# A change to a kernel

A Trainium2 kernel in raw Bass. Each change is traced through the code before it is run; then its result is given, and at the end why.

## The inputs

From the reference program:

~~~python
kernel_name = 'mk_adaln_ffn_d2_seqx_r8_3db213'
~~~

The reference program's inputs, by name, type and shape:

~~~text
x: float32 [128, 32, 256]
itok_B_0_7: int32 [128]
fside_8xS_0: float32 [8, 32]
itok_B_0_6: int32 [128]
L0_cond_weights: float32 [8, 32, 32]
L0_ffn_gate_w: float32 [8, 256]
L0_ffn_w1: float32 [8, 176, 256]
L0_ffn_w2: float32 [8, 256, 176]
L0_ffn_w3: float32 [8, 176, 256]
L0_ffn_sw1: float32 [352, 256]
L0_ffn_sw2: float32 [256, 352]
L0_ffn_sw3: float32 [352, 256]
L1_cond_W: float32 [256, 256]
L1_cond_A: float32 [8, 16, 256]
L1_cond_Bm: float32 [8, 256, 16]
L1_cond_scalings: float32 [8]
L1_ffn_w_gating: float32 [2, 256, 1024]
L1_ffn_w_linear: float32 [1024, 256]
~~~

## The kernel

This version passes the check below. Parts that the changes do not touch are left out, as marked.

~~~python
from contextlib import ExitStack
import numpy as np
import concourse.bass as bass
from concourse import mybir
F32 = mybir.dt.float32
F32R = mybir.dt.float32r
BF16 = mybir.dt.bfloat16
F8 = mybir.dt.float8e4
I32 = mybir.dt.int32
ALU = mybir.AluOpType
ACT = mybir.ActivationFunctionType
AX = mybir.AxisListType
P = 128
BATCH, CH, D = 128, 32, 256
TOK = BATCH * CH
TILES = TOK // P
GT = 4
GTOK = GT * P
GROUPS = TILES // GT
BPT = P // CH
E, INNER = 8, 176
SHARED = 2 * INNER
HALF = INNER // 2
SC = 118
SCH = [(0, SC), (SC, SC), (2 * SC, SHARED - 2 * SC)]
KC = D // P
HID = 1024
HC = HID // P
SLOT_TILES = 2 * TILES + E
PAIRS = SLOT_TILES // 2
QUADS = SLOT_TILES // 4
W_STEPS = QUADS - 2
TAIL = 2 * TILES
TROW = 34
C_ID, C_LOW, C_BLK, C_CH, C_N16, C_PART, C_DESC, C_EXCL, C_J = 0, 128, 256, 260, 261, 262, 264, 272, 336
C_PACK = C_J + SLOT_TILES
C_DUMP = C_PACK + SLOT_TILES
C_COLS = C_DUMP + E
FP8_MAX = 240.0
COND = ((0, 1), (2, 4))
def adaln_ffn(nc, ids, consts, table, x, gate, sw13, sw2, rw13, rw2, l1w, scal, wgate, wlin, out, slots_in, slots_out):
    x_t = x.rearrange("(g j p) f -> g p j f", j=GT, p=P)
    out_t = out.rearrange("(g j p) f -> g p j f", j=GT, p=P)
    sin_t = slots_in[0:SLOT_TILES * P].rearrange("(i j p) f -> i p j f", j=2, p=P)
# ... lines 45 to 47 left out
    with ctx:
        base = [(nc.sbuf_base + 63) // 64 * 64]
        def at(name, shape, dt, place=None):
            place = base if place is None else place
            size = int(np.prod(shape[1:])) * mybir.dt.size(dt)
            t = nc.alloc_sbuf_tensor_at(name, shape, dt, offset=place[0])
            place[0] += (size + 63) // 64 * 64
            return t
        def sem(name):
            return ctx.enter_context(nc.semaphore(name))
        def psum(name, shape, dt=F32):
            return ctx.enter_context(nc.psum_tensor(name, shape, dt))
        cst = at("cst", [P, C_COLS], F32)
# ... lines 61 to 66 left out
        amask = at("amask", [P, BATCH], F32)
# ... lines 68 to 76 left out
        xt = at("xt", [P, TILES, D], F32)
        ring_at = base[0]
# ... lines 79 to 102 left out
        wl8 = at("wl8", [P, HC, D], F8, pc)
        assert pc[0] <= top_at, (pc[0], top_at)
        pa = [ring_at]
        idi = at("idi", [P, 2, BATCH], I32, pa)
        idf = at("idf", [P, 2, BATCH], F32, pa)
        sel = at("sel", [P, TILES, BPT], F32, pa)
        subj = at("subj", [P, TILES], F32, pa)
        rowi = at("rowi", [P, TILES], I32, pa)
        wrow = at("wrow", [P, TILES, TROW], F32, pa)
        gatew = at("gatew", [P, KC, E], F32, pa)
        scl = at("scl", [P, 1], F32, pa)
        bd = at("bd", [P, GT, BPT, CH], F32, pa)
        xtr = at("xtr", [P, 2, GT, D], F32, pa)
        xtT = at("xtT", [P, GT, KC, P], F32, pa)
        routing_at = pa[0]
        swst = at("swst", [P, KC * 2 * SHARED], F32, pa)
        sw2st = at("sw2st", [SC, 3 * D], F32, pa)
        px = [pc[0]]
# ... lines 121 to 128 left out
        hidden_s = hidden("", ps_)
        assert ps_[0] <= routing_at, (ps_[0], routing_at)
        pl = [rings_at]
        hidden_late = hidden("_late", pl)
# ... lines 133 to 169 left out
        xm = at("xm", [P, 2, GT, D], F32, q)
# ... lines 171 to 179 left out
        act8 = at("act8", [P, HC, GTOK], F8, q)
        ob = at("ob", [P, GT, D], BF16, q)
        fin = at("fin", [P, 2, GT, D], F32, q)
        assert q[0] <= after_routed
        bank = [psum(f"bank{i}", [P, 512]) for i in range(8)]
        S = {}
        def s(name):
            if name not in S:
                S[name] = sem(name)
            return S[name]
        for name in ("ids_in const_in gate_in sw_in x_ready rows_ready zeroed c_link c_prep rowi_ready bd_ready "
                     "cond_done xt_ready T_done xtT_ready logit_psum logit_kept "
                     "m_sub m_exp r_ob r_rank r_link r_slots r_pads r_expert sw_hi sw_split scattered "
                     "xs_in xs_T xs_hi xs_split g_done u_done sil_ready h_ready hh_ready hs_split z_done z_added "
                     "rw_in rw_hi rw_split "
                     "xr_T xr_hi xr_split up_done silr_ready hr_ready hr_T hr_hi hr_split y_done y_kept "
                     "l1_in l1_hi l1_ready y_stored "
                     "comb_a comb_done xm_T xm_hi xm_split xa_done xa_m xa_hi xa_split H_done h8_ready "
                     "gate_done up2_done gel_ready ff1_ready act_ready act8_ready down_done ob_ready fin_ready").split():
            s(name)
        x_in = [sem(f"x_in{g}") for g in range(GROUPS)]
        w_in = [sem(f"w_in{g}") for g in range(GROUPS)]
        xt_kept = [sem(f"xt_kept{k}") for k in range(2)]
        xg_in = [sem(f"xg_in{k}") for k in range(2)]
        y_out = [sem(f"y_out{k}") for k in range(2)]
        yg_in = [sem(f"yg_in{k}") for k in range(2)]
        o_out = [sem(f"o_out{k}") for k in range(2)]
        ident = cst[:, C_ID:C_ID + P]
        block = ctx.enter_context(nc.Block())
        @block.sync
        def _(sp):
            sp.dma_start(cst[:, :], consts).then_inc(s("const_in"), 16)
            sp.dma_start(idi[:, :, :], ids.partition_broadcast(P)).then_inc(s("ids_in"), 16)
            for g in range(GROUPS):
                if g == 2:
                    sp.wait_ge(w_in[0], 16 * GT)
                sp.dma_start(xres[:, g * GT:(g + 1) * GT, :], x_t[g]).then_inc(x_in[g], 16)
                if g == 0:
                    sp.dma_start(gatew[:, :, :], gate).then_inc(s("gate_in"), 16)
                    sp.dma_start(scl[:, :], scal).then_inc(s("gate_in"), 16)
                if g == 2:
                    sp.dma_start(swst[:, :], sw13).then_inc(s("sw_in"), 16)
                    sp.dma_start(sw2st[:, :], sw2).then_inc(s("sw_in"), 16)
            for g in range(GROUPS):
                sp.wait_ge(x_in[g], 16)
                sp.sem_inc(s("x_ready"), 1)
            sp.wait_ge(s("c_prep"), 3)
            sp.dma_start(tail, zero[:, :].unsqueeze(1).broadcast_to([P, SLOT_TILES - TAIL, D])).then_inc(s("zeroed"), 16)
            with sp.Fori(0, GROUPS // 2) as half:
                for k in range(2):
                    i = half * 2 + k
                    sp.wait_ge(s("xt_ready"), i * GT + GT)
                    sp.dma_start(xt[:, bass.ds(i * GT, GT), :], xtr[:, k]).then_inc(xt_kept[k], 16)
            sp.wait_ge(xt_kept[0], 16 * GROUPS // 2)
            sp.dma_start(xs[:, :, :], xt[:, 0:GT, :]).then_inc(s("xs_in"), 16)
            sp.wait_ge(xt_kept[1], 16 * GROUPS // 2)
            sp.dma_start(w13raw[:, :, :].rearrange("p a f -> p (a f)"), rw13.rearrange("p a f -> p (a f)")).then_inc(s("rw_in"), 16)
            sp.dma_start(w2raw[:, :, :].rearrange("p a f -> p (a f)"), rw2.rearrange("p a f -> p (a f)")).then_inc(s("rw_in"), 16)
            with sp.Fori(1, GROUPS) as i:
                sp.wait_ge(s("xs_T"), i)
                sp.dma_start(xs[:, :, :], xt[:, bass.ds(i * GT, GT), :]).then_inc(s("xs_in"), 16)
            sp.wait_ge(s("scattered"), 16 * (2 * TILES + E))
            sp.wait_ge(s("xs_in"), 16 * GROUPS)
            sp.dma_start(xg[:, 0], sin_t[0]).then_inc(xg_in[0], 16)
            sp.dma_start(xg[:, 1], sin_t[1]).then_inc(xg_in[1], 16)
            sp.dma_start(l1st[:, :, :], l1w).then_inc(s("l1_in"), 16)
            for k in range(2):
                sp.wait_ge(s("xr_T"), k + 1)
                sp.dma_start(xg[:, k], sin_t[k + 2]).then_inc(xg_in[k], 16)
            with sp.Fori(1, PAIRS // 2 - 1) as half:
                i = half * 2
                for k in range(2):
                    sp.wait_ge(s("xr_T"), i + k + 1)
                    sp.dma_start(xg[:, k], sin_t[bass.ds(i + k + 2, 1)].rearrange("a p j f -> p (a j) f")).then_inc(xg_in[k], 16)
                    sp.wait_ge(s("y_kept"), i + k - 1)
                    sp.dma_start(sout_t[bass.ds(i + k - 2, 1)].rearrange("a p j f -> p (a j) f"), yr[:, k].rearrange("p (j f) -> p j f", j=2)).then_inc(y_out[k], 16)
                for st, src, cols in ((wgst, wgate, KC * 2 * HID // W_STEPS), (wlst, wlin, HC * D // W_STEPS)):
                    sp.dma_start(st[:, bass.ds(half * cols - cols, cols)], src[:, bass.ds(half * cols - cols, cols)]
# ... lines 258 to 261 left out
            for k in range(2):
                sp.wait_ge(y_out[k], 16 * PAIRS // 2)
            sp.sem_inc(s("y_stored"), 1)
            with sp.Fori(0, GROUPS // 2) as half:
                i = half * 2
                for k in range(2):
                    sp.wait_ge(s("fin_ready"), (i + k) * 2 + 2)
                    sp.dma_start(out_t[bass.ds(i + k, 1)].rearrange("a p j f -> p (a j) f"), fin[:, k]).then_inc(o_out[k], 16)
            for k in range(2):
                sp.wait_ge(o_out[k], 16 * GROUPS // 2)
        @block.gpsimd
        def _(pool):
            pool.memset(onesc[:, :], 1.0).then_inc(s("c_prep"), 1)
            pool.memset(onesb[:, :], 1.0).then_inc(s("c_prep"), 1)
            pool.memset(zero[:, :], 0.0).then_inc(s("c_prep"), 1)
            pool.wait_ge(s("rowi_ready"), 1)
            for g in range(GROUPS):
                for t in range(g * GT, (g + 1) * GT):
                    pool.indirect_dma_start(out=wrow[:, t, :], out_offset=None, in_=table,
                                            in_offset=bass.IndirectOffsetOnAxis(rowi[:, t:t + 1], 0)).then_inc(w_in[g], 16)
                if g >= 1:
                    pool.wait_ge(w_in[g - 1], 16 * GT)
                    pool.sem_inc(s("rows_ready"), 1)
            pool.wait_ge(w_in[GROUPS - 1], 16 * GT)
            pool.sem_inc(s("rows_ready"), 1)
            pool.wait_ge(s("r_slots"), 1)
            pool.wait_ge(s("zeroed"), 16)
            for k in range(2):
                pool.wait_ge(xt_kept[k], 16 * GROUPS // 2)
            for t in range(TILES):
                for k in range(2):
                    pool.indirect_dma_start(out=slots_in, out_offset=bass.IndirectOffsetOnAxis(slot[:, k, t:t + 1], 0),
                                            in_=xt[:, t, :], in_offset=None).then_inc(s("scattered"), 16)
            pool.wait_ge(s("r_pads"), 1)
            for e in range(E):
                pool.indirect_dma_start(out=slots_in, out_offset=bass.IndirectOffsetOnAxis(padi[:, e:e + 1], 0),
                                        in_=zero[:, :], in_offset=None).then_inc(s("scattered"), 16)
            pool.wait_ge(s("y_stored"), 1)
            def gather(g):
                if g >= 2:
                    pool.wait_ge(s("comb_done"), (g - 1) * GT)
                for j in range(GT):
                    for k, buf in enumerate((ga, gb)):
                        pool.indirect_dma_start(out=buf[:, g % 2, j, :], out_offset=None, in_=slots_out,
                                                in_offset=bass.IndirectOffsetOnAxis(slot[:, k, g * GT + j:g * GT + j + 1], 0)
                                                ).then_inc(yg_in[g % 2], 16)
            def final(g):
                for h in range(2):
                    pool.wait_ge(s("ob_ready"), g * 2 + h + 1)
                    if h == 0 and g >= 2:
                        pool.wait_ge(o_out[g % 2], 16 * (g // 2))
                    pool.tensor_tensor(fin[:, g % 2, 2 * h:2 * h + 2, :].rearrange("p a b -> p (a b)"),
                                       xm[:, g % 2, 2 * h:2 * h + 2, :].rearrange("p a b -> p (a b)"),
                                       ob[:, 2 * h:2 * h + 2, :].rearrange("p a b -> p (a b)"), ALU.add
                                       ).then_inc(s("fin_ready"), 1)
            gather(0)
            gather(1)
            for g in range(GROUPS):
                if g >= 1:
                    final(g - 1)
                if g + 2 < GROUPS:
                    gather(g + 2)
            final(GROUPS - 1)
        @block.scalar
        def _(act):
            def conditioned(i, k):
                if not isinstance(i, int) or i >= 2:
                    act.wait_ge(xt_kept[k], i * 8 - 8 * k)
                    act.wait_ge(s("T_done"), i * 2 - 2)
                for j in range(GT):
                    act.wait_ge(s("cond_done"), i * GT + j // 2 * 2 + 2)
                    act.activation(xtr[:, k, j, :], bank[COND[k][j // 2]][:, (j % 2) * D:(j % 2 + 1) * D], ACT.Identity,
                                   bias=wrow[:, bass.ds(i * GT + j, 1), CH:CH + 1].rearrange("p a b -> p (a b)")
                                   ).then_inc(s("xt_ready"), 1)
            conditioned(0, 0)
            conditioned(1, 1)
# ... lines 338 to 343 left out
            def shared_x_hi(i, first=False):
                act.wait_ge(s("xs_T"), i + 1)
                if not first:
                    act.wait_ge(s("u_done"), i * 3)
                for c in range(KC):
                    act.activation(xsh[:, c, :], bank[4 + c][:, :], ACT.Copy).then_inc(s("xs_hi"), 1)
            def shared_act(i, buffers=hidden_s, first=False):
                sil, hsf, hsh, _ = buffers
                for c, (_, rows) in enumerate(SCH):
                    b = c % 2
                    act.wait_ge(s("g_done"), i * 3 + c + 1)
                    if c >= 2:
                        act.wait_ge(s("h_ready"), i * 3 + c - 1)
                    act.activation(sil[0:rows, b, :], bank[b][0:rows, :], ACT.Silu).then_inc(s("sil_ready"), 1)
                    act.wait_ge(s("h_ready"), i * 3 + c + 1)
                    if c == 0 and not first:
                        act.wait_ge(s("z_done"), i * 2)
                    act.activation(hsh[0:rows, c, :], hsf[0:rows, b, :], ACT.Copy).then_inc(s("hh_ready"), 1)
            def routed_weight_hi(i):
                act.wait_ge(s("rw_in"), 32)
# ... lines 364 to 368 left out
            shared_x_hi(0, True)
            act.wait_ge(s("m_sub"), 1)
            act.activation(r2[:, :, :], r1[:, :, :], ACT.Exp).then_inc(s("m_exp"), 1)
            shared_act(0, first=True)
            shared_x_hi(1)
            routed_weight_hi(0)
            with act.Fori(1, GROUPS - 1) as i:
# ... lines 376 to 441 left out
            def ffn(g, first=False, last=False):
                for c in range(HC):
                    gelu(g, c, first)
                if not last:
                    x_hi(g + 1)
                down_out(g, 0, first)
                if not last:
                    xa_hi(g + 1)
                down_out(g, 1, first)
# ... lines 451 to 457 left out
        def _(dve):
            def stand(g, col):
                if not isinstance(g, int):
                    dve.tensor_copy(spare[:, col:col + 1], cst[:, 0:1])
            links = [0]
            def link(ins):
                links[0] += 1
                ins.then_inc(s("c_link"), 1)
                dve.wait_ge(s("c_link"), links[0])
            dve.wait_ge(s("ids_in"), 16)
            dve.wait_ge(s("const_in"), 16)
            link(dve.tensor_copy(idf[:, :, :], idi[:, :, :]))
            link(dve.tensor_tensor(sel[:, :, :], idf[:, 0, :].rearrange("p (t b) -> p t b", b=BPT),
                                   cst[:, C_BLK:C_BLK + BPT].unsqueeze(1).broadcast_to([P, TILES, BPT]), ALU.mult))
            link(dve.tensor_reduce(subj[:, :], sel[:, :, :], AX.X, ALU.add))
            dve.tensor_scalar(rowi[:, :], subj[:, :], float(CH), cst[:, C_CH:C_CH + 1], ALU.mult, ALU.add
                              ).then_inc(s("rowi_ready"), 1)
            dve.tensor_copy(lowb[:, :], cst[:, C_LOW:C_LOW + P])
            def block_diagonal(i):
                if isinstance(i, int) and i == 0:
                    dve.wait_ge(w_in[0], 16 * GT)
                else:
                    dve.wait_ge(s("rows_ready"), i + 1)
                    dve.wait_ge(s("cond_done"), i * GT)
                dve.tensor_tensor(
                    bd[:, :, :, :], wrow[:, bass.ds(i * GT, GT), 0:CH].unsqueeze(2).broadcast_to([P, GT, BPT, CH]),
                    cst[:, C_BLK:C_BLK + BPT].unsqueeze(1).unsqueeze(3).broadcast_to([P, GT, BPT, CH]), ALU.mult
                    ).then_inc(s("bd_ready"), 1)
            def keep_xT(i, first=False):
                if not first:
                    dve.wait_ge(s("logit_psum"), i)
                for h in range(2):
                    dve.wait_ge(s("T_done"), i * 2 + h + 1)
                    dve.tensor_copy(xtT[:, 2 * h:2 * h + 2].rearrange("p a b c -> p (a b c)"),
                                    bank[6 + h][:, :]).then_inc(s("xtT_ready"), 1)
            def keep_logits(i):
                dve.wait_ge(s("logit_psum"), i + 1)
                dve.tensor_copy(logit[:, bass.ds(i * GT, GT), :].rearrange("p a b -> p (a b)"),
                                bank[3][:, 0:GT * E]).then_inc(s("logit_kept"), 1)
            def keep_xT_logits(i):
                keep_xT(i)
                keep_logits(i - 1)
            block_diagonal(0)
            block_diagonal(1)
            dve.wait_ge(s("gate_in"), 32)
            dve.tensor_scalar(amask[:, :], idf[:, 1, :], cst[:, C_N16:C_N16 + 1], scl[:, 0:1], ALU.is_equal, ALU.mult)
            block_diagonal(2)
            keep_xT(0, True)
            dve.wait_ge(s("sw_in"), 32)
            dve.wait_ge(s("sw_hi"), 1)
            dve.tensor_tensor(sw13l[:, :, :].rearrange("p a b -> p (a b)"), swst[:, :],
# ... lines 509 to 512 left out
                block_diagonal(i + 2)
                keep_xT_logits(i)
            for i in range(GROUPS - 2, GROUPS):
                keep_xT_logits(i)
            keep_logits(GROUPS - 1)
            def shared_x_lo(i):
                for c in range(KC):
                    dve.wait_ge(s("xs_hi"), i * KC + c + 1)
                    dve.tensor_tensor(xsl[:, c, :], bank[4 + c][:, :], xsh[:, c, :].bitcast(F32),
                                      ALU.subtract).then_inc(s("xs_split"), 1)
            def shared_mul(i, chunks=range(3), buffers=hidden_s):
                sil, hsf, hsh, hsl = buffers
                for c in chunks:
                    rows, b = SCH[c][1], c % 2
                    dve.wait_ge(s("sil_ready"), i * 3 + c + 1)
                    dve.wait_ge(s("u_done"), i * 3 + c + 1)
                    dve.tensor_tensor(hsf[0:rows, b, :], sil[0:rows, b, :], bank[2 + b][0:rows, :],
                                      ALU.mult).then_inc(s("h_ready"), 1)
                    dve.wait_ge(s("hh_ready"), i * 3 + c + 1)
                    dve.tensor_tensor(hsl[0:rows, c, :], hsf[0:rows, b, :], hsh[0:rows, c, :].bitcast(F32),
                                      ALU.subtract).then_inc(s("hs_split"), 1)
            def add_shared(i):
                for h in range(2):
                    dve.wait_ge(s("z_done"), i * 2 + h + 1)
                    rows = xres[:, bass.ds(i * GT + 2 * h, 2), :].rearrange("p a b -> p (a b)")
                    dve.tensor_tensor(rows, rows, bank[6 + h][:, :], ALU.add).then_inc(s("z_added"), 1)
            def routed_weight_lo(i):
                dve.wait_ge(s("rw_hi"), i + 1)
# ... lines 541 to 545 left out
            def over_e(v):
                return v.unsqueeze(2).broadcast_to([P, TILES, E])
            desc = cst[:, C_DESC:C_DESC + E].unsqueeze(1).broadcast_to([P, TILES, E])
            dve.wait_ge(s("logit_kept"), GROUPS)
            link(dve.tensor_reduce(s1[:, :], logit[:, :, :], AX.X, ALU.max))
            dve.tensor_tensor(r1[:, :, :], logit[:, :, :], over_e(s1[:, :]), ALU.subtract).then_inc(s("m_sub"), 1)
            shared_x_lo(0)
            dve.wait_ge(s("m_exp"), 1)
            link(dve.tensor_reduce(s2[:, :], r2[:, :, :], AX.X, ALU.add))
            link(dve.reciprocal(s1[:, :], s2[:, :]))
# ... lines 556 to 648 left out
            def combine_a(g, k, j):
                dve.scalar_tensor_tensor(ga[:, k, j, :], ga[:, k, j, :], prob[:, 0, bass.ds(g * GT + j, 1)],
                                         xres[:, bass.ds(g * GT + j, 1), :].rearrange("p a b -> p (a b)"),
                                         ALU.mult, ALU.add).then_inc(s("comb_a"), 1)
            def combine_b(g, k, j):
                dve.wait_ge(s("comb_a"), g * GT + j + 1)
                dve.scalar_tensor_tensor(xm[:, k, j, :], gb[:, k, j, :], prob[:, 1, bass.ds(g * GT + j, 1)],
                                         ga[:, k, j, :], ALU.mult, ALU.add).then_inc(s("comb_done"), 1)
            def gathered(g, k):
                dve.wait_ge(yg_in[k], g * 64 + 128 - 64 * k)
            def x_lo(g):
                for c in range(KC):
                    dve.wait_ge(s("xm_hi"), g * KC + c + 1)
                    dve.tensor_tensor(xml[:, c, :], bank[4 + c][:, :], xmh[:, c, :].bitcast(F32),
                                      ALU.subtract).then_inc(s("xm_split"), 1)
            def xa_mask(g):
                nb = GT * BPT
                dve.wait_ge(s("xa_done"), g + 1)
                dve.tensor_tensor(xaf[:, :].rearrange("p (b c) -> p b c", b=nb), bank[4][:, :].rearrange("p (b c) -> p b c", b=nb),
                                  amask[:, bass.ds(g * nb, nb)].unsqueeze(2).broadcast_to([P, nb, CH]),
                                  ALU.mult).then_inc(s("xa_m"), 1)
            def xa_lo(g):
                dve.wait_ge(s("xa_hi"), g + 1)
# ... lines 672 to 678 left out
            def gated(g, c, first):
# ... lines 680 to 685 left out
                if c >= 1:
                    dve.wait_ge(s("act_ready"), g * HC + c)
                dve.tensor_tensor(actb[:, c % 4, :], gel[:, b, :], ff1[:, b, :], ALU.mult).then_inc(s("act_ready"), 1)
                if c >= 1:
                    to_act8(c - 1)
                if c == HC - 1:
                    dve.wait_ge(s("act_ready"), g * HC + HC)
                    stand(g, 0)
                    to_act8(c)
            def to_act8(c):
                dve.tensor_scalar(act8[:, c, :], actb[:, c % 4, :], FP8_MAX, -FP8_MAX, ALU.min, ALU.max,
                                  saturate=False).then_inc(s("act8_ready"), 1)
            dve.wait_ge(s("y_stored"), 1)
            shared_mul(GROUPS - 1, buffers=hidden_late)
            gathered(0, 0)
            for j in range(GT):
                combine_a(0, 0, j)
            for j in range(GT):
                combine_b(0, 0, j)
            add_shared(GROUPS - 1)
            x_lo(0)
            xa_mask(0)
            xa_lo(0)
            to_h8(0, 0)
            def ffn(g, k, first, last):
                if not last:
                    gathered(g + 1, 1 - k)
                    for j in range(GT):
                        combine_a(g + 1, 1 - k, j)
                for c in range(HC):
                    gated(g, c, first)
                    if last:
                        continue
                    if 1 <= c <= GT:
                        if not first and c % 2 == 1:
                            dve.wait_ge(s("fin_ready"), g * 2 - 1 + c // 2)
                        combine_b(g + 1, 1 - k, c - 1)
                if not last:
                    x_lo(g + 1)
                    xa_mask(g + 1)
                    xa_lo(g + 1)
                    to_h8(g + 1, 1 - k)
            ffn(0, 0, True, False)
            with dve.Fori(0, GROUPS // 2 - 1) as half:
                for k in range(2):
                    ffn(half * 2 + 1 + k, 1 - k, False, False)
            ffn(GROUPS - 1, 1, False, True)
        @block.tensor
        def _(pe):
            def stand(g, bk):
                if not isinstance(g, int):
                    pe.matmul(bank[bk][0:32, 0:2], onesc[:, 0:32], onesc[:, 0:2], start=True, stop=True)
            def three(dst, ah, al, bh, bl, first, last):
                pe.matmul(dst, al, bh, start=first, stop=False, skip_group_check=True)
                pe.matmul(dst, ah, bl, start=False, stop=False, skip_group_check=True)
                return pe.matmul(dst, ah, bh, start=False, stop=last, skip_group_check=True)
            def shared_T(i, first=False):
                pe.wait_ge(s("xs_in"), (i + 1) * 16)
                if not first:
                    pe.wait_ge(s("xs_split"), i * KC)
                for c in range(KC):
                    for j in range(GT):
                        ins = pe.transpose(bank[4 + c][:, j * P:(j + 1) * P], xs[:, j, c * P:(c + 1) * P], ident)
                ins.then_inc(s("xs_T"), 1)
            def condition(i, k):
                pe.wait_ge(s("bd_ready"), i + 1)
                pe.wait_ge(s("x_ready"), i + 1)
                if not isinstance(i, int) or i >= 2:
                    pe.wait_ge(s("xt_ready"), i * GT - GT)
                for j in range(GT):
                    pe.matmul(bank[COND[k][j // 2]][:, (j % 2) * D:(j % 2 + 1) * D], bd[:, j].rearrange("p a b -> p (a b)"),
                              xres[:, bass.ds(i * GT + j, 1), :].rearrange("p a b -> p (a b)"),
                              start=True, stop=True).then_inc(s("cond_done"), 1)
            def transpose_xt(i, k, first=False):
                for h in range(2):
                    pe.wait_ge(s("xt_ready"), i * GT + 2 * h + 2)
                    if not first:
                        pe.wait_ge(s("xtT_ready"), i * 2)
                    for j in range(2 * h, 2 * h + 2):
                        for c in range(KC):
                            col = ((j - 2 * h) * KC + c) * P
                            ins = pe.transpose(bank[6 + h][:, col:col + P], xtr[:, k, j, c * P:(c + 1) * P], ident)
                    ins.then_inc(s("T_done"), 1)
            def router(i, first=False):
                pe.wait_ge(s("gate_in"), 32)
                pe.wait_ge(s("xtT_ready"), i * 2 + 2)
                if not first:
                    pe.wait_ge(s("logit_kept"), i)
                for j in range(GT):
                    for c in range(KC):
                        ins = pe.matmul(bank[3][:, j * E:(j + 1) * E], xtT[:, j, c, :], gatew[:, c, :],
                                        start=(c == 0), stop=(c == KC - 1), skip_group_check=True)
                ins.then_inc(s("logit_psum"), 1)
            condition(0, 0)
# ... lines 780 to 789 left out
                    router(i - 1)
            condition(GROUPS - 1, 1)
            transpose_xt(GROUPS - 2, 0)
            router(GROUPS - 3)
            transpose_xt(GROUPS - 1, 1)
            router(GROUPS - 2)
            shared_T(0, True)
            router(GROUPS - 1)
            def ranks():
                pe.wait_ge(s("r_ob"), 1)
                pe.wait_ge(s("h_ready"), 2)
                hot = ohb[:, :, :].rearrange("p t e -> p (t e)")
                pe.matmul(bank[3][:, 0:TILES * E], lowb[:, :], hot, start=True, stop=False, skip_group_check=True)
                pe.wait_ge(s("c_prep"), 3)
                for d in range(1, TILES):
                    pe.matmul(bank[3][:, d * E:TILES * E], onesb[:, :], hot[:, 0:(TILES - d) * E],
                              start=False, stop=(d == TILES - 1), skip_group_check=True)
                pe.matmul(bank[3][:, TILES * E:TILES * E + E], onesb[:, :], cntb[:, :], start=False, stop=True,
                          skip_group_check=True).then_inc(s("r_rank"), 1)
            def shared_up(i, first=False):
                pe.wait_ge(s("xs_split"), (i + 1) * KC)
                for c, (r0, rows) in enumerate(SCH):
                    for bk, off, done in ((c % 2, 0, "g_done"), (2 + c % 2, SHARED, "u_done")):
                        if c >= 2 or not first:
                            pe.wait_ge(s("sil_ready" if bk < 2 else "h_ready"), i * 3 + (c - 1 if c >= 2 else 0))
                        for k in range(KC):
                            col = off + r0
                            ins = three(bank[bk][0:rows, :], sw13h[:, k, col:col + rows], sw13l[:, k, col:col + rows],
                                        xsh[:, k, :], xsl[:, k, :], k == 0, k == KC - 1)
                        ins.then_inc(s(done), 1)
            def shared_down(i, buffers=hidden_s, first=False):
                _, _, hsh, hsl = buffers
                if not first:
                    pe.wait_ge(s("z_added"), i * 2)
                for c, (_, rows) in enumerate(SCH):
                    pe.wait_ge(s("hs_split"), i * 3 + c + 1)
                    for j in range(GT):
                        ins = three(bank[6 + j // 2][:, (j % 2) * D:(j % 2 + 1) * D],
                                    hsh[0:rows, c, j * P:(j + 1) * P], hsl[0:rows, c, j * P:(j + 1) * P],
                                    sw2h[0:rows, c, :], sw2l[0:rows, c, :], c == 0 and j % 2 == 0, c == 2)
                        if c == 2 and j % 2 == 1:
                            ins.then_inc(s("z_done"), 1)
# ... lines 832 to 908 left out
            def mid_T(g, k, first=False):
                pe.wait_ge(s("comb_done"), (g + 1) * GT)
                if not first:
                    pe.wait_ge(s("h8_ready"), g * KC)
                for c in range(KC):
                    for j in range(GT):
                        ins = pe.transpose(bank[4 + c][:, j * P:(j + 1) * P], xm[:, k, j, c * P:(c + 1) * P], ident)
                ins.then_inc(s("xm_T"), 1)
            def adapters_down(g):
                pe.wait_ge(s("xm_split"), (g + 1) * KC)
                for c in range(KC):
                    ins = three(bank[4][:, :], l1h[:, 2, c * P:(c + 1) * P], l1l[:, 2, c * P:(c + 1) * P],
                                xmh[:, c, :], xml[:, c, :], c == 0, c == KC - 1)
                ins.then_inc(s("xa_done"), 1)
            def linear(g):
                for o in range(KC):
                    if o == 1:
                        pe.wait_ge(s("xa_m"), g + 1)
                    o_at = slice(o * P, (o + 1) * P)
                    for c in range(KC):
                        three(bank[5 - o][:, :], l1h[:, c, o_at], l1l[:, c, o_at], xmh[:, c, :], xml[:, c, :], c == 0, False)
                pe.wait_ge(s("xa_split"), g + 1)
                for o in range(KC):
                    o_at = slice(o * P, (o + 1) * P)
                    three(bank[5 - o][:, :], l1h[:, 3, o_at], l1l[:, 3, o_at], xah[:, :], xal[:, :], False, True
                          ).then_inc(s("H_done"), 1)
            def ffn_up(g, k, c, first):
# ... lines 936 to 938 left out
                if c >= 2 or not first:
                    pe.wait_ge(s("ff1_ready"), g * HC + c - 1)
                stand(g, b)
                for half, bk, done in ((0, b, "gate_done"), (1, 2 + b, "up2_done")):
# ... lines 943 to 946 left out
            def ffn_down(g, half, first):
                if not first:
                    pe.wait_ge(s("ob_ready"), g * 2)
                elif half == 0:
                    pe.wait_ge(s("z_added"), 2 * GROUPS)
                pe.wait_ge(s("act8_ready"), (g + 1) * HC)
                stand(g, 6 + half)
                for j in range(2 * half, 2 * half + 2):
                    for c in range(HC):
                        ins = pe.matmul(bank[6 + j // 2][:, (j % 2) * D:(j % 2 + 1) * D], act8[:, c, j * P:(j + 1) * P],
                                        wl8[:, c, :], start=(c == 0), stop=(c == HC - 1), skip_group_check=True)
                    if j % 2 == 1:
                        ins.then_inc(s("down_done"), 1)
            shared_up(GROUPS - 1)
            pe.wait_ge(s("y_kept"), PAIRS)
            shared_down(GROUPS - 1, hidden_late)
            pe.wait_ge(s("l1_ready"), 2)
            mid_T(0, 0, True)
            adapters_down(0)
            linear(0)
            def ffn(g, k, first=False, last=False):
                for c in range(HC):
                    ffn_up(g, k, c, first)
                if not last:
                    mid_T(g + 1, 1 - k)
                ffn_down(g, 0, first)
                if not last:
                    adapters_down(g + 1)
                    linear(g + 1)
                ffn_down(g, 1, first)
# ... lines 977 to 1000 left out
def kernel(x, itok_B_0_7, fside_8xS_0, itok_B_0_6, L0_cond_weights, L0_ffn_gate_w, L0_ffn_w1, L0_ffn_w2, L0_ffn_w3,
# ... lines 1002 to 1006 left out
    sw2 = np.zeros((3, SC, D), f)
    for c, (r0, rows) in enumerate(SCH):
        sw2[c, :rows] = L0_ffn_sw2.T[r0:r0 + rows]
    table = np.concatenate([L0_cond_weights.reshape(E * CH, CH), fside_8xS_0.reshape(E * CH, 1), np.zeros((E * CH, 1), f)], 1)
    l1w = np.stack([L1_cond_W.T[:P], L1_cond_W.T[P:],
                    np.concatenate([L1_cond_A.reshape(P, D).T[:P], L1_cond_A.reshape(P, D).T[P:]], 1),
                    L1_cond_Bm.transpose(0, 2, 1).reshape(P, D)], 1)
    ins = {
        "ids": np.stack([itok_B_0_7, itok_B_0_6]),
        "consts": _constants(),
        "table": table,
        "x": x.reshape(TOK, D),
# ... lines 1019 to 1030 left out
    for name, a in ins.items():
        a = np.ascontiguousarray(a)
        arrays[f"in_{name}"] = a
        args.append(nc.dram_tensor(f"in_{name}", a.shape, mybir.dt.from_np(a.dtype), kind="ExternalInput").ap())
    out = nc.dram_tensor("out_x", (TOK, D), F32, kind="ExternalOutput").ap()
    slots_in = nc.dram_tensor("slots_in", ((SLOT_TILES + E) * P, D), F32).ap()
    slots_out = nc.dram_tensor("slots_out", (SLOT_TILES * P, D), F32).ap()
# ... lines 1038 to 1041 left out
~~~

## The check

Each version is built for the chip and then run in the instruction-level simulator with its race detector on. The run must end, and the outputs must be finite and agree with the reference within bounds. A version can fail by a data race, a semaphore race, a deadlock, NaN or inf, wrong values, a read of memory that it has not written, or a refusal by the build. The simulator fills memory that was never written with NaN and refuses most reads of bytes that still belong to an earlier tile.

## Change 1, to the kernel above

~~~diff
--- before.py
+++ after.py
@@ -37,8 +37,8 @@
 C_DUMP = C_PACK + SLOT_TILES
 C_COLS = C_DUMP + E
 FP8_MAX = 240.0
-COND = ((0, 1), (2, 4))
-def adaln_ffn(nc, ids, consts, table, x, gate, sw13, sw2, rw13, rw2, l1w, scal, wgate, wlin, out, slots_in, slots_out):
+COND = ((0, 1), (2, 3))
+def adaln_ffn(nc, subjects, adapters, consts, table, x, gate, sw13, sw2, rw13, rw2, l1w, scal, wgate, wlin, out, slots_in, slots_out):
     x_t = x.rearrange("(g j p) f -> g p j f", j=GT, p=P)
     out_t = out.rearrange("(g j p) f -> g p j f", j=GT, p=P)
     sin_t = slots_in[0:SLOT_TILES * P].rearrange("(i j p) f -> i p j f", j=2, p=P)
@@ -103,10 +103,8 @@
         wl8 = at("wl8", [P, HC, D], F8, pc)
         assert pc[0] <= top_at, (pc[0], top_at)
         pa = [ring_at]
-        idi = at("idi", [P, 2, BATCH], I32, pa)
-        idf = at("idf", [P, 2, BATCH], F32, pa)
-        sel = at("sel", [P, TILES, BPT], F32, pa)
-        subj = at("subj", [P, TILES], F32, pa)
+        idi = at("idi", [P, BATCH], I32, pa)
+        subj = at("subj", [P, TILES], I32, pa)
         rowi = at("rowi", [P, TILES], I32, pa)
         wrow = at("wrow", [P, TILES, TROW], F32, pa)
         gatew = at("gatew", [P, KC, E], F32, pa)
@@ -114,6 +112,7 @@
         bd = at("bd", [P, GT, BPT, CH], F32, pa)
         xtr = at("xtr", [P, 2, GT, D], F32, pa)
         xtT = at("xtT", [P, GT, KC, P], F32, pa)
+        pa[0] = max(pa[0], ring_at + 4 * 10 * GTOK)
         routing_at = pa[0]
         swst = at("swst", [P, KC * 2 * SHARED], F32, pa)
         sw2st = at("sw2st", [SC, 3 * D], F32, pa)
@@ -187,7 +186,7 @@
             if name not in S:
                 S[name] = sem(name)
             return S[name]
-        for name in ("ids_in const_in gate_in sw_in x_ready rows_ready zeroed c_link c_prep rowi_ready bd_ready "
+        for name in ("ids_in subj_in const_in gate_in sw_in x_ready rows_ready zeroed c_link c_prep rowi_ready bd_ready "
                      "cond_done xt_ready T_done xtT_ready logit_psum logit_kept "
                      "m_sub m_exp r_ob r_rank r_link r_slots r_pads r_expert sw_hi sw_split scattered "
                      "xs_in xs_T xs_hi xs_split g_done u_done sil_ready h_ready hh_ready hs_split z_done z_added "
@@ -195,28 +194,31 @@
                      "xr_T xr_hi xr_split up_done silr_ready hr_ready hr_T hr_hi hr_split y_done y_kept "
                      "l1_in l1_hi l1_ready y_stored "
                      "comb_a comb_done xm_T xm_hi xm_split xa_done xa_m xa_hi xa_split H_done h8_ready "
-                     "gate_done up2_done gel_ready ff1_ready act_ready act8_ready down_done ob_ready fin_ready").split():
+                     "gate_done up2_done gel_ready ff1_ready act_ready act8_ready down_done ob_ready fin_ready last0 last1").split():
             s(name)
         x_in = [sem(f"x_in{g}") for g in range(GROUPS)]
         w_in = [sem(f"w_in{g}") for g in range(GROUPS)]
         xt_kept = [sem(f"xt_kept{k}") for k in range(2)]
         xg_in = [sem(f"xg_in{k}") for k in range(2)]
         y_out = [sem(f"y_out{k}") for k in range(2)]
+        first_in = [sem(f"first_in{j}") for j in range(GT)]
         yg_in = [sem(f"yg_in{k}") for k in range(2)]
         o_out = [sem(f"o_out{k}") for k in range(2)]
         ident = cst[:, C_ID:C_ID + P]
         block = ctx.enter_context(nc.Block())
         @block.sync
         def _(sp):
+            sp.dma_start(subj[:, :], subjects).then_inc(s("subj_in"), 16)
             sp.dma_start(cst[:, :], consts).then_inc(s("const_in"), 16)
-            sp.dma_start(idi[:, :, :], ids.partition_broadcast(P)).then_inc(s("ids_in"), 16)
             for g in range(GROUPS):
-                if g == 2:
+                if g == 1:
                     sp.wait_ge(w_in[0], 16 * GT)
                 sp.dma_start(xres[:, g * GT:(g + 1) * GT, :], x_t[g]).then_inc(x_in[g], 16)
                 if g == 0:
                     sp.dma_start(gatew[:, :, :], gate).then_inc(s("gate_in"), 16)
                     sp.dma_start(scl[:, :], scal).then_inc(s("gate_in"), 16)
+                if g == 1:
+                    sp.dma_start(idi[:, :], adapters.partition_broadcast(P)).then_inc(s("ids_in"), 16)
                 if g == 2:
                     sp.dma_start(swst[:, :], sw13).then_inc(s("sw_in"), 16)
                     sp.dma_start(sw2st[:, :], sw2).then_inc(s("sw_in"), 16)
@@ -225,14 +227,18 @@
                 sp.sem_inc(s("x_ready"), 1)
             sp.wait_ge(s("c_prep"), 3)
             sp.dma_start(tail, zero[:, :].unsqueeze(1).broadcast_to([P, SLOT_TILES - TAIL, D])).then_inc(s("zeroed"), 16)
-            with sp.Fori(0, GROUPS // 2) as half:
+            def keep_xt(i, k):
+                sp.wait_ge(s("xt_ready"), i * GT + GT)
+                sp.dma_start(xt[:, bass.ds(i * GT, GT), :], xtr[:, k]).then_inc(xt_kept[k], 16)
+            with sp.Fori(0, GROUPS // 2 - 1) as half:
                 for k in range(2):
-                    i = half * 2 + k
-                    sp.wait_ge(s("xt_ready"), i * GT + GT)
-                    sp.dma_start(xt[:, bass.ds(i * GT, GT), :], xtr[:, k]).then_inc(xt_kept[k], 16)
-            sp.wait_ge(xt_kept[0], 16 * GROUPS // 2)
+                    keep_xt(half * 2 + k, k)
+            sp.wait_ge(xt_kept[0], 16 * (GROUPS // 2 - 1))
             sp.dma_start(xs[:, :, :], xt[:, 0:GT, :]).then_inc(s("xs_in"), 16)
-            sp.wait_ge(xt_kept[1], 16 * GROUPS // 2)
+            for k in range(2):
+                keep_xt(GROUPS - 2 + k, k)
+            for k in range(2):
+                sp.wait_ge(xt_kept[k], 16 * GROUPS // 2)
             sp.dma_start(w13raw[:, :, :].rearrange("p a f -> p (a f)"), rw13.rearrange("p a f -> p (a f)")).then_inc(s("rw_in"), 16)
             sp.dma_start(w2raw[:, :, :].rearrange("p a f -> p (a f)"), rw2.rearrange("p a f -> p (a f)")).then_inc(s("rw_in"), 16)
             with sp.Fori(1, GROUPS) as i:
@@ -262,13 +268,18 @@
             for k in range(2):
                 sp.wait_ge(y_out[k], 16 * PAIRS // 2)
             sp.sem_inc(s("y_stored"), 1)
-            with sp.Fori(0, GROUPS // 2) as half:
+            with sp.Fori(0, GROUPS // 2 - 1) as half:
                 i = half * 2
                 for k in range(2):
                     sp.wait_ge(s("fin_ready"), (i + k) * 2 + 2)
                     sp.dma_start(out_t[bass.ds(i + k, 1)].rearrange("a p j f -> p (a j) f"), fin[:, k]).then_inc(o_out[k], 16)
-            for k in range(2):
-                sp.wait_ge(o_out[k], 16 * GROUPS // 2)
+            sp.wait_ge(s("fin_ready"), 2 * GROUPS - 2)
+            sp.dma_start(out_t[GROUPS - 2], fin[:, 0]).then_inc(o_out[0], 16)
+            for h, ready in ((0, "last0"), (1, "last1")):
+                sp.wait_ge(s(ready), 1)
+                sp.dma_start(out_t[GROUPS - 1][:, 2 * h:2 * h + 2, :], fin[:, 1, 2 * h:2 * h + 2, :]).then_inc(o_out[1], 16)
+            sp.wait_ge(o_out[0], 16 * GROUPS // 2)
+            sp.wait_ge(o_out[1], 16 * GROUPS // 2 + 16)
         @block.gpsimd
         def _(pool):
             pool.memset(onesc[:, :], 1.0).then_inc(s("c_prep"), 1)
@@ -304,7 +315,7 @@
                     for k, buf in enumerate((ga, gb)):
                         pool.indirect_dma_start(out=buf[:, g % 2, j, :], out_offset=None, in_=slots_out,
                                                 in_offset=bass.IndirectOffsetOnAxis(slot[:, k, g * GT + j:g * GT + j + 1], 0)
-                                                ).then_inc(yg_in[g % 2], 16)
+                                                ).then_inc(yg_in[g % 2] if g else first_in[j], 16)
             def final(g):
                 for h in range(2):
                     pool.wait_ge(s("ob_ready"), g * 2 + h + 1)
@@ -321,7 +332,6 @@
                     final(g - 1)
                 if g + 2 < GROUPS:
                     gather(g + 2)
-            final(GROUPS - 1)
         @block.scalar
         def _(act):
             def conditioned(i, k):
@@ -464,12 +474,8 @@
                 links[0] += 1
                 ins.then_inc(s("c_link"), 1)
                 dve.wait_ge(s("c_link"), links[0])
-            dve.wait_ge(s("ids_in"), 16)
+            dve.wait_ge(s("subj_in"), 16)
             dve.wait_ge(s("const_in"), 16)
-            link(dve.tensor_copy(idf[:, :, :], idi[:, :, :]))
-            link(dve.tensor_tensor(sel[:, :, :], idf[:, 0, :].rearrange("p (t b) -> p t b", b=BPT),
-                                   cst[:, C_BLK:C_BLK + BPT].unsqueeze(1).broadcast_to([P, TILES, BPT]), ALU.mult))
-            link(dve.tensor_reduce(subj[:, :], sel[:, :, :], AX.X, ALU.add))
             dve.tensor_scalar(rowi[:, :], subj[:, :], float(CH), cst[:, C_CH:C_CH + 1], ALU.mult, ALU.add
                               ).then_inc(s("rowi_ready"), 1)
             dve.tensor_copy(lowb[:, :], cst[:, C_LOW:C_LOW + P])
@@ -490,17 +496,18 @@
                     dve.wait_ge(s("T_done"), i * 2 + h + 1)
                     dve.tensor_copy(xtT[:, 2 * h:2 * h + 2].rearrange("p a b c -> p (a b c)"),
                                     bank[6 + h][:, :]).then_inc(s("xtT_ready"), 1)
-            def keep_logits(i):
+            def keep_logits(i, bk=5):
                 dve.wait_ge(s("logit_psum"), i + 1)
                 dve.tensor_copy(logit[:, bass.ds(i * GT, GT), :].rearrange("p a b -> p (a b)"),
-                                bank[3][:, 0:GT * E]).then_inc(s("logit_kept"), 1)
-            def keep_xT_logits(i):
+                                bank[bk][:, 0:GT * E]).then_inc(s("logit_kept"), 1)
+            def keep_xT_logits(i, bk=5):
                 keep_xT(i)
-                keep_logits(i - 1)
+                keep_logits(i - 1, bk)
             block_diagonal(0)
             block_diagonal(1)
             dve.wait_ge(s("gate_in"), 32)
-            dve.tensor_scalar(amask[:, :], idf[:, 1, :], cst[:, C_N16:C_N16 + 1], scl[:, 0:1], ALU.is_equal, ALU.mult)
+            dve.wait_ge(s("ids_in"), 16)
+            dve.tensor_scalar(amask[:, :], idi[:, :], cst[:, C_N16:C_N16 + 1], scl[:, 0:1], ALU.is_equal, ALU.mult)
             block_diagonal(2)
             keep_xT(0, True)
             dve.wait_ge(s("sw_in"), 32)
@@ -513,8 +520,7 @@
                 block_diagonal(i + 2)
                 keep_xT_logits(i)
             for i in range(GROUPS - 2, GROUPS):
-                keep_xT_logits(i)
-            keep_logits(GROUPS - 1)
+                keep_xT_logits(i, 1)
             def shared_x_lo(i):
                 for c in range(KC):
                     dve.wait_ge(s("xs_hi"), i * KC + c + 1)
@@ -546,10 +552,11 @@
             def over_e(v):
                 return v.unsqueeze(2).broadcast_to([P, TILES, E])
             desc = cst[:, C_DESC:C_DESC + E].unsqueeze(1).broadcast_to([P, TILES, E])
+            shared_x_lo(0)
+            keep_logits(GROUPS - 1, 1)
             dve.wait_ge(s("logit_kept"), GROUPS)
             link(dve.tensor_reduce(s1[:, :], logit[:, :, :], AX.X, ALU.max))
             dve.tensor_tensor(r1[:, :, :], logit[:, :, :], over_e(s1[:, :]), ALU.subtract).then_inc(s("m_sub"), 1)
-            shared_x_lo(0)
             dve.wait_ge(s("m_exp"), 1)
             link(dve.tensor_reduce(s2[:, :], r2[:, :, :], AX.X, ALU.add))
             link(dve.reciprocal(s1[:, :], s2[:, :]))
@@ -655,7 +662,7 @@
                 dve.scalar_tensor_tensor(xm[:, k, j, :], gb[:, k, j, :], prob[:, 1, bass.ds(g * GT + j, 1)],
                                          ga[:, k, j, :], ALU.mult, ALU.add).then_inc(s("comb_done"), 1)
             def gathered(g, k):
-                dve.wait_ge(yg_in[k], g * 64 + 128 - 64 * k)
+                dve.wait_ge(yg_in[k], g * 64 + 64 * k)
             def x_lo(g):
                 for c in range(KC):
                     dve.wait_ge(s("xm_hi"), g * KC + c + 1)
@@ -697,11 +704,12 @@
                                   saturate=False).then_inc(s("act8_ready"), 1)
             dve.wait_ge(s("y_stored"), 1)
             shared_mul(GROUPS - 1, buffers=hidden_late)
-            gathered(0, 0)
             for j in range(GT):
+                dve.wait_ge(first_in[j], 32)
                 combine_a(0, 0, j)
-            for j in range(GT):
-                combine_b(0, 0, j)
+                if j >= 1:
+                    combine_b(0, 0, j - 1)
+            combine_b(0, 0, GT - 1)
             add_shared(GROUPS - 1)
             x_lo(0)
             xa_mask(0)
@@ -730,6 +738,14 @@
                 for k in range(2):
                     ffn(half * 2 + 1 + k, 1 - k, False, False)
             ffn(GROUPS - 1, 1, False, True)
+            for h in range(2):
+                dve.wait_ge(s("ob_ready"), 2 * GROUPS - 1 + h)
+                if h == 0:
+                    dve.wait_ge(o_out[1], 16 * (GROUPS // 2 - 1))
+                dve.tensor_tensor(fin[:, 1, 2 * h:2 * h + 2, :].rearrange("p a b -> p (a b)"),
+                                  xm[:, 1, 2 * h:2 * h + 2, :].rearrange("p a b -> p (a b)"),
+                                  ob[:, 2 * h:2 * h + 2, :].rearrange("p a b -> p (a b)"), ALU.add
+                                  ).then_inc(s(f"last{h}"), 1)
         @block.tensor
         def _(pe):
             def stand(g, bk):
@@ -766,14 +782,14 @@
                             col = ((j - 2 * h) * KC + c) * P
                             ins = pe.transpose(bank[6 + h][:, col:col + P], xtr[:, k, j, c * P:(c + 1) * P], ident)
                     ins.then_inc(s("T_done"), 1)
-            def router(i, first=False):
+            def router(i, first=False, bk=5):
                 pe.wait_ge(s("gate_in"), 32)
                 pe.wait_ge(s("xtT_ready"), i * 2 + 2)
                 if not first:
                     pe.wait_ge(s("logit_kept"), i)
                 for j in range(GT):
                     for c in range(KC):
-                        ins = pe.matmul(bank[3][:, j * E:(j + 1) * E], xtT[:, j, c, :], gatew[:, c, :],
+                        ins = pe.matmul(bank[bk][:, j * E:(j + 1) * E], xtT[:, j, c, :], gatew[:, c, :],
                                         start=(c == 0), stop=(c == KC - 1), skip_group_check=True)
                 ins.then_inc(s("logit_psum"), 1)
             condition(0, 0)
@@ -790,11 +806,12 @@
                     router(i - 1)
             condition(GROUPS - 1, 1)
             transpose_xt(GROUPS - 2, 0)
-            router(GROUPS - 3)
+            pe.wait_ge(s("logit_kept"), GROUPS - 3)
+            shared_T(0, True)
+            router(GROUPS - 3, bk=1)
             transpose_xt(GROUPS - 1, 1)
-            router(GROUPS - 2)
-            shared_T(0, True)
-            router(GROUPS - 1)
+            router(GROUPS - 2, bk=1)
+            router(GROUPS - 1, bk=1)
             def ranks():
                 pe.wait_ge(s("r_ob"), 1)
                 pe.wait_ge(s("h_ready"), 2)
@@ -809,6 +826,8 @@
             def shared_up(i, first=False):
                 pe.wait_ge(s("xs_split"), (i + 1) * KC)
                 for c, (r0, rows) in enumerate(SCH):
+                    if c == 1 and first:
+                        pe.wait_ge(s("logit_kept"), GROUPS)
                     for bk, off, done in ((c % 2, 0, "g_done"), (2 + c % 2, SHARED, "u_done")):
                         if c >= 2 or not first:
                             pe.wait_ge(s("sil_ready" if bk < 2 else "h_ready"), i * 3 + (c - 1 if c >= 2 else 0))
@@ -817,11 +836,12 @@
                             ins = three(bank[bk][0:rows, :], sw13h[:, k, col:col + rows], sw13l[:, k, col:col + rows],
                                         xsh[:, k, :], xsl[:, k, :], k == 0, k == KC - 1)
                         ins.then_inc(s(done), 1)
-            def shared_down(i, buffers=hidden_s, first=False):
+            def shared_down(i, buffers=hidden_s, first=False, chunks=range(3)):
                 _, _, hsh, hsl = buffers
                 if not first:
                     pe.wait_ge(s("z_added"), i * 2)
-                for c, (_, rows) in enumerate(SCH):
+                for c in chunks:
+                    rows = SCH[c][1]
                     pe.wait_ge(s("hs_split"), i * 3 + c + 1)
                     for j in range(GT):
                         ins = three(bank[6 + j // 2][:, (j % 2) * D:(j % 2 + 1) * D],
@@ -949,19 +969,23 @@
                     pe.wait_ge(s("ob_ready"), g * 2)
                 elif half == 0:
                     pe.wait_ge(s("z_added"), 2 * GROUPS)
-                pe.wait_ge(s("act8_ready"), (g + 1) * HC)
+                pe.wait_ge(s("act8_ready"), g * HC + HC - 1)
                 stand(g, 6 + half)
-                for j in range(2 * half, 2 * half + 2):
-                    for c in range(HC):
-                        ins = pe.matmul(bank[6 + j // 2][:, (j % 2) * D:(j % 2 + 1) * D], act8[:, c, j * P:(j + 1) * P],
-                                        wl8[:, c, :], start=(c == 0), stop=(c == HC - 1), skip_group_check=True)
-                    if j % 2 == 1:
-                        ins.then_inc(s("down_done"), 1)
+                for c in range(HC):
+                    if c == HC - 1 and half == 0:
+                        pe.wait_ge(s("act8_ready"), (g + 1) * HC)
+                        stand(g, 7)
+                    for j in range(2 * half, 2 * half + 2):
+                        ins = pe.matmul(bank[6 + half][:, (j % 2) * D:(j % 2 + 1) * D], act8[:, c, j * P:(j + 1) * P],
+                                        wl8[:, c, :], start=(c == 0 and j % 2 == 0), stop=(c == HC - 1),
+                                        skip_group_check=True)
+                ins.then_inc(s("down_done"), 1)
             shared_up(GROUPS - 1)
             pe.wait_ge(s("y_kept"), PAIRS)
-            shared_down(GROUPS - 1, hidden_late)
+            shared_down(GROUPS - 1, hidden_late, chunks=range(2))
             pe.wait_ge(s("l1_ready"), 2)
             mid_T(0, 0, True)
+            shared_down(GROUPS - 1, hidden_late, chunks=[2])
             adapters_down(0)
             linear(0)
             def ffn(g, k, first=False, last=False):
@@ -1012,7 +1036,8 @@
                     np.concatenate([L1_cond_A.reshape(P, D).T[:P], L1_cond_A.reshape(P, D).T[P:]], 1),
                     L1_cond_Bm.transpose(0, 2, 1).reshape(P, D)], 1)
     ins = {
-        "ids": np.stack([itok_B_0_7, itok_B_0_6]),
+        "subjects": np.repeat(itok_B_0_7, CH).reshape(TILES, P).T,
+        "adapters": itok_B_0_6,
         "consts": _constants(),
         "table": table,
         "x": x.reshape(TOK, D),
~~~

### Trace

1. Hunks in order.
- COND moves the k=1 second bank from 4 to 3; `ids` splits into `subjects` and `adapters`.
- `idi` shrinks, `subj` becomes I32, `idf` and `sel` go, and `pa[0]` gets a floor of 20480 bytes.
- New semaphores: `subj_in`, `last0`, `last1`, `first_in[j]`.
- SP: load order changes, `keep_xt` is split into 6+2 groups with the first `xs` load between, and the last store is split.
- Pool: the first gather signals `first_in`; `final(7)` is gone.
- DVE: `rowi` comes straight from `subj`, `amask` from `idi`; logits are read from bank 5 or 1; `shared_x_lo(0)` is earlier; the first combine is interleaved; the last add moves to DVE.
- PE: router bank, `shared_T(0)` earlier, a wait in `shared_up`, `shared_down` chunks, c-outer `ffn_down`.

2. Inputs. `np.repeat(ids, 32).reshape(32,128).T` is [128,32], so `subj[p,t]` is the subject of token 128t+p, which the block select computed before. DVE waits `subj_in` 16 and `const_in` 16, one DMA each. `rowi` = subj*32 + C_CH has small integers, exact in fp32; the Trainium skill (VectorE) states integer operands are converted. `amask` reads `idi` after `ids_in` 16. That DMA sits behind SP's `w_in[0]` 64, which needs only `rowi_ready`. DVE issues that before it waits for `ids_in`, so no cycle. `x_in` loads do not depend on DVE beyond that.

3. Space. New pa: 512+128+128+4352+64+64+2048+8192+4096 = 19584 bytes, lifted to 20480. Before it was 21632. If `hidden` holds 2+2+3+3 rows of GTOK fp32, it takes exactly 20480, and `ps_[0] <= routing_at` holds at equality. `hidden` and the start of `ps_` are left out. `swst` moves down by 1152 bytes.

4. Conditioning banks. k=0 uses 0,1; k=1 uses 2,3. `condition(i)` waits `xt_ready` i*4-4, so for i=3 that is 8, group 1 read from banks 2,3. Router groups 0..4 use bank 5, nobody else's until `shared_T(0)`. Bank 4 is idle until then.

5. Does `shared_T(0)` overwrite unread logits in bank 5? It waits `logit_kept` 5; DVE's loop, i=1..5, keeps logits 0..4 from bank 5. Router(4) precedes on PE. Closed by `pe.wait_ge(s("logit_kept"), GROUPS - 3)`.

6. Router(5) in bank 1: group 6's conditioned values sat in 0,1. `transpose_xt(6,0)` waited `xt_ready` 28 before it, so ACT has read them. DVE's static loop reads logits 5 and 6 from bank 1, and `keep_logits(7,1)` the last. Router(6) waits `logit_kept` 6, router(7) waits 7. `shared_up` c=0 uses banks 0 and 2; group 7's values in bank 2 were read by `xt_ready` 32. c=1 uses banks 1 and 3 after `logit_kept` 8. Closed.

7. Is there a cycle around the early `shared_T(0)`? It needs `xs_in` 16; SP needs `xt_kept[0]` 48, i.e. groups 0,2,4, plus groups up to 5 issued, needing `xt_ready` 24. None of that needs router(5). ACT's conditioned(7) needs `T_done` 12 and `xt_kept[1]` 48, both available. DVE keep_xT(6) waits `logit_psum` 6 = router(5), which needs `xtT_ready` 12 and `logit_kept` 5. DVE `shared_x_lo(0)` needs `xs_hi`, ACT after conditioned(7) and `xs_T` 1. `m_sub` comes later, as ACT expects. No cycle.

8. The `xs` load formerly carried `xt_kept[0]` 64 through `xs_T`; now only 48. With `ps_` starting at `ring_at`, `hsf` at 4096..8192 would meet `xtr[:,0]` at 7296, still read by the group 6 keep DMA. What orders this? `xtr[:,1]` had no such printed chain before either: ACT's printed waits reach only 48, yet the hidden buffers covered it. So a wait for the keep DMAs must be in left-out DVE or ACT lines; whether it covers both k cannot be seen. This stays an open risk. SP's own `rw` load waits 64 on both.

9. First gather: ga and gb for each j give 32 on `first_in[j]`. `yg_in` counts: g=2,k=0 → 128; g=4 → 256; g=1,k=1 → 128; g=7 → 512. Each matches 128 per gather after the first is excluded. combine_b(j-1) waits `comb_a` j, incremented in DVE order.

10. Last group. SP's loop stores groups 0..5; `fin_ready` 14 then gates group 6. `o_out[0]` ends at 64; `o_out[1]` is 48+16+16 = 80, matching the wait. DVE overwrites `fin[:,1]` only after `o_out[1]` 48, and the next increment on it comes only after `last0`, so no other increment can meet the wait. `ob_ready` 15 and 16 gate the halves; ACT's second half is disjoint. Pool's final(6) reads `ob` before ACT rewrites it, guarded in left-out `down_out`; counts up to 14 still arrive.

11. `ffn_down`. The j-even c=0 start clears the bank's bits, and j-odd c=0 with start False overwrites, as the Trainium skill on PSUM states for disjoint columns. `act8_ready` g*8+7 covers chunks 0..6; chunk 7 waits for 8(g+1) in half 0, and half 1 follows on PE. The added `stand(g, 7)` writes bank 7, not the bank 6 accumulation; `ob_ready` 2g says bank 7 was read. `down_done` still rises once per half.

12. `shared_down` chunks: 0,1, then `mid_T(0)` in banks 4,5, then chunk 2 into 6,7. DVE finishes comb_done 4 before `add_shared(7)`, so no cycle. `xm_T` now fires before chunk 2 has read `hsh`/`hsl` late and `sw2h`/`sw2l`. ACT may write `xmh` meanwhile. ga, gb and xm were already written while `hidden_late` was live, so those are disjoint; `xmh` is placed next after xm in left-out lines, so overlap cannot be shown. `xml` still waits for `add_shared(7)`, which needs `z_done`.

13. Weighing: every printed count, bank and flag closes. The riskiest new access in print is `shared_T(0)` on bank 5, closed by `logit_kept` 5. The residual risk is a data race by overlay, in steps 8 and 12, resting on unseen lines. The forecast is a pass.

Verdict before the run: it passes the check (chance of passing: 66 in 100).

### Result

The version failed with a data race.

~~~text
RaceCondition: Single-core race (core 0)
WRITE(hsh_100) without proper synchronization with prior op READ(xtr_91) that updates xt_kept0 to 64, but this WRITE only waited on xt_kept0 >= 48. The prior op is SDMA packets on HWDGE queue of SP (qSPDynamicHW) engines 0,1,2,3,4,5,6,7,8,9,10,11,12,13,14,15 (#23 on engine 0).
Prior Instruction I-224 :  SP DMACopy wait:S[xt_ready]>=28 out=[dt.float32@xt_64_set+6144:[[8192, 128], [1, 1024]]] in=[dt.float32@xtr_91_set:[[2048, 128], [1, 1024]]] queue=qSPDynamicHW mode=Copy oob_is_err=True cce_op=AluOpType.bypass single_packet=False ant_dge_precooked=False  update:S[xt_kept0]+=16
Current Instruction I-1097 : ACT Activation wait:S[h_ready]>=1 out=[dt.float32r@hsh_100_set:[[1536, 118], [1, 512]]] in=[dt.float32@hsf_99_set:[[1024, 118], [1, 512]], 0, 1, 0] func=ActivationFunctionType.Copy  update:S[hh_ready]++1
~~~

## Trying a fix

Step 8 left this open: group 6's keep raises `xt_kept0` to 64, while `xs_T` now proves 48. Ring order, with the `xs` load last, formerly covered both `xtr` halves, needing no unseen wait. ACT must wait for both at 64 before `hsh`; `sil_ready` and `hh_ready` extend that to DVE.

~~~diff
--- before.py
+++ after.py
@@ -380,4 +380,6 @@
             act.wait_ge(s("m_sub"), 1)
             act.activation(r2[:, :, :], r1[:, :, :], ACT.Exp).then_inc(s("m_exp"), 1)
+            for k in range(2):
+                act.wait_ge(xt_kept[k], 16 * GROUPS // 2)
             shared_act(0, first=True)
             shared_x_hi(1)
~~~

Both semaphores end at 64, so no later increment can meet the waits. SP issues both last keeps after `xt_ready` 28 and 32, which ACT raised earlier, so no cycle arises. Every hidden write follows ACT's wait directly or through `sil_ready`. The space total is unchanged. What may have been hidden is step 12: `mid_T(0)` before the last `shared_down` chunk, should unseen `xmh` overlap the late hidden buffers. A pass is likelier than not. Chance of passing: 72 in 100.

The patched version passed the check.

The run confirms that the two waits close the reported race and that no second fault follows; the patched version was not run on a chip. It cures the fault. ACT's first hidden writes no longer overlap the last two keeps, while the early `xs` load and `shared_T(0)` stay early. The message names only `xt_kept0`, so the need for the wait on `xt_kept[1]` rests on the printed order, and no run tested that wait or the other hunks alone. The forecast's doubt about `xmh` was a guess at left-out lines.

## Why change 1 failed

A write over a DMA's source needs proof that the read is done. Within one ring a later packet's write follows an earlier packet's read, so the completion of a load issued after all the keeps, on the same rings, proved that. The load is now issued before the keeps of groups 6 and 7 and cannot prove it for them.

The Trainium skill (DMA) states that only the full completion semaphore shows a transfer done, so a chip could store overwritten rows in `xt`. How often it would is not run.

The trace in hindsight. Step 8 found the lowered count and the source `xtr[:, 0]`, then let it go: "a wait for the keep DMAs must be in left-out DVE or ACT lines". The ground was that `xtr[:, 1]` had no printed chain before either. It had one: the first `xs` load was issued on SP after group 7's keep, and ring order put its writes after that keep's reads. For k=0 the full wait stood in print as well, and the change lowered it.

No printed line replaced either. In the printed call order `shared_x_hi(0, True)`, the `m_sub` wait, `Exp`, `shared_act(0, first=True)`, nothing waits on `xt_kept`, and SP's later waits for 64 gate only loads that ACT consumes after `shared_act(0)`.

Step 7 used the 48 only to exclude a cycle, which is right. Step 13 then ranked bank 5 above this open race. Its "every printed count, bank and flag closes" is false: the lowered wait is a printed count, and no printed wait closes it for the hidden buffers. Step 12's doubt about `xmh` concerns lines that the patched version leaves as they were, and the check raised nothing there. The message's row steps 1024 and 1536 agree with step 3's two and three rows.

To carry over. When a load is issued earlier, list every later access that relied on its old semaphore wait, or on the load's old place in the ring, through that load's chain, in particular writes to buffers laid over the source of a DMA. Find for each another proof: a wait that reaches the full count or, for a write over the source, the completion of a load issued later on the same rings.
